# A change to a kernel

A Trainium2 kernel in raw Bass. Each change is traced through the code before it is run; then its result is given, and at the end why.

## The inputs

From the reference program:

~~~python
kernel_name = 'mk_perceiver_d1_seqx_r2_6412f3'
~~~

The reference program's inputs, by name, type and shape:

~~~text
x: float32 [1, 512, 1024]
ctx_512: float32 [1, 8192, 256]
L0_xattn_Wq: float32 [1024, 1024]
L0_xattn_Wkv_expand: float32 [2048, 256]
L0_xattn_Wout: float32 [1024, 1024]
L0_attn_w_gate: float32 [5632, 1024]
L0_attn_norm_gate: float32 [1024]
L0_attn_w_down: float32 [1024, 2816]
L0_attn_norm_down: float32 [2816]
L0_ffn_rms_weight: float32 [1024]
L0_ffn_router_w: float32 [1024, 8]
L0_ffn_w_gate: float32 [8, 1024, 512]
L0_ffn_w_up: float32 [8, 1024, 512]
L0_ffn_w_down: float32 [8, 512, 1024]
L0_ffn_sw_gate: float32 [1024, 512]
L0_ffn_sw_up: float32 [1024, 512]
L0_ffn_sw_down: float32 [512, 1024]
~~~

## The kernel

This version passes the check below. Parts that the changes do not touch are left out, as marked.

~~~python
from contextlib import ExitStack
import concourse.bass as bass
from concourse import mybir
P = 128
TOK, DM, LAT = 512, 1024, 256
NT = TOK // P
KD = DM // P
KL = LAT // P
NH, HD = 16, 64
NPAIR = NH // 2
FB, KB = 2816, 22
GC, GW = 11, 256
NE, FE, KE = 8, 512, 4
NGRP = NE + 1
RAW = 2048
NABS = 2 * GC + GC
NS = 3
R = 160
TAIL_R = R - P
MAXT = NS + NE + (2 * TOK - 1) // R
XT_TILES = MAXT + 2
HEAD = ((0, 0), (0, 1), (0, 2), (1, 0), (1, 1), (1, 2), (0, 3), (1, 3))
BLK0 = NS - 1
GATHER = (XT_TILES - BLK0) * R
DRAM_TILES = MAXT + NT + 2
NZERO = (XT_TILES - NS) * R // (P // 2)
TB = (0, 1)
# ... lines 28 to 34 stand in the diff
YB = ((6, 0), (1, 2), (4, 5), (3, 7))
ZB = (0, 1, 4, 3)
WQA = 6
WARM = 20
HGRP = ((0, 8), (8, 16), (16, 22))
WO_ORDER = (0, 1, 3, 2)
M_FIRST = (2, 3, 4, 5, 0, 1)
LAST = ((8, 0), (8, 1), (9, 0), (9, 1), (10, 0), (10, 1), (8, 2), (8, 3), (9, 2), (9, 3), (10, 2), (10, 3))
DORD = (0, 2, 1, 3, 4, 5, 6, 7, 8, 9, 10)
# ... lines 44 to 50 stand in the diff
SOFF = dict(HBLK)
TBLK = [(0, 0), (1, 512), (3, 896), (2, 1024)]
TOFF = dict(TBLK)
STRIP = 1280
MBLK = ((384, 128, True), (768, 256, True), (1152, 128, True))
f32, f32r, bf16 = mybir.dt.float32, mybir.dt.float32r, mybir.dt.bfloat16
i16, i32, u32 = mybir.dt.int16, mybir.dt.int32, mybir.dt.uint32
ALU, ACT, AX = mybir.AluOpType, mybir.ActivationFunctionType, mybir.AxisListType
def program(nc, x, ctxT, wv, wqk, wo, wbit, n_gate, n_down, n_rms, wrt, wmoe, out, rows_dram):
    es = ExitStack()
    with es:
        sem_names = []
        def sem(name):
            sem_names.append(name)
            return es.enter_context(nc.semaphore(name))
        base = (nc.sbuf_base + 63) // 64 * 64
        class Region:
            def __init__(self, at):
                self.at = at
            def __call__(self, name, shape, dt):
                n = 2 if dt in (bf16, i16) else 4
                for s in shape[1:]:
                    n *= s
                t = nc.alloc_sbuf_tensor_at(name, shape, dt, offset=self.at)
                self.at += (n + 31) // 32 * 32
                assert self.at <= nc.sbuf_usable_end, (name, self.at)
                return t
        keep = Region(base)
        XRES = keep("XRES", [P, NT, DM], f32)
        IDF = keep("IDF", [P, P], f32)
        IDB = keep("IDB", [P, P], bf16)
        MASK = keep("MASK", [P, 2 * P], bf16)
        TRI = keep("TRI", [P, P], bf16)
        ONEB = keep("ONEB", [P, P], bf16)
        ONEF = keep("ONEF", [P, P], f32)
        CST = keep("CST", [P, 4], f32)
        BN = keep("BN", [P, NT, 2, 6], f32)
        MV = keep("MV", [P, NT, 2], f32)
        SM = keep("SM", [P, 128], f32)
        ACCW = keep("ACCW", [P, NABS], f32)
        IOTA8 = keep("IOTA8", [P, 8], f32)
        CNT = keep("CNT", [1, 32], i32)
        SLOT = keep("SLOT", [P, 2, NT], i32)
        RT = keep("RT", [P, 512], f32)
        M0B = keep("M0B", [P, 2, NT, 8], bf16)
        MSB = keep("MSB", [P, NT, 8], bf16)
        I8 = keep("I8", [P, NT, 8], u32)
        BH = keep("BH", [P, NT, 7, 6], f32)
        MVH = keep("MVH", [P, NT, 2], f32)
        AMAX = keep("AMAX", [P, 7, NT], f32)
        SEED = keep("SEED", [P, 4], i32)
        NM = RT[:, 0:8].rearrange("p (a b) -> p a b", a=2)
        RS = RT[:, 8:16].rearrange("p (a b) -> p a b", a=2)
        RSI = RT[:, 16:24].rearrange("p (a b) -> p a b", a=2)
        WS = RT[:, 24:26]
        MC = RT[:, 26:28]
        SW = RT[:, 28:30]
        E1 = RT[:, 32:36].rearrange("p (a b) -> p a b", b=1)
        WT = RT[:, 36:48].rearrange("p (a b) -> p a b", b=NT)
        LG = RT[:, 64:96].rearrange("p (a b) -> p a b", b=8)
        M8 = RT[:, 96:128].rearrange("p (a b) -> p a b", b=8)
        I8F = RT[:, 128:160].rearrange("p (a b) -> p a b", b=8)
        CTF = RT[:, 160:192]
        NEF = RT[:, 192:200]
        AT = RT[:, 200:232].rearrange("p (a b) -> p a b", b=8)
        SLM = RT[:, 232:296].rearrange("p (k t e) -> p k t e", k=2, t=NT)
        SLF = RT[:, 296:304]
        POS = RT[:, 304:344]
        WR = keep("WR", [P, KD, 8], f32)
        start = keep.at
        a = Region(start)
# ... lines 122 to 228 left out
        bank = [BK[i // 3][:, i % 3 * 512:i % 3 * 512 + 512] if i < 6 else BK[i - 4][:, :] for i in range(8)]
        S = {}
        def s(name):
            if name not in S:
                S[name] = sem(name)
            return S[name]
        for n in ("const", "v_eps", "sqrt", "ln",
# ... lines 236 to 241 left out
                  "rnd", "tern_a", "tern", "g_pe", "silu", "h", "hq", "ht_pe", "hqt", "d_pe", "x3", "sh_last",
                  "h3", "h3t_pe", "h3t_a", "h3t_d", "lg_pe", "lgs", "lgt_pe", "pos_rd", "top", "e1", "pos_pe", "cnt", "slots", "scat", "pself", "zero",
# ... lines 244 to 334 left out
        def _(e):
# ... lines 336 to 425 left out
            def group_loads(gi, first):
                for j in (1, 2, 3, 0, 4, 5) if first else range(6):
                    if first and j < 4:
                        e.wait_ge(s("ternd"), DORD.index((10, 5, 6, 7)[j]) + 1)
                    elif first:
# ... lines 431 to 488 left out
        def _(e):
# ... lines 490 to 561 left out
            def newton(n):
# ... lines 563 to 566 left out
                for step in range(3):
# ... lines 568 to 571 left out
                    if step < 2:
# ... lines 573 to 604 left out
        def _(e):
# ... lines 606 to 870 left out
            def second_residual(t):
                for q in range(2):
                    v = XRES[:, t, q * 512:q * 512 + 512]
                    e.wait_ge(s("d_pe"), 2 * t + q + 1)
                    ins = e.scalar_tensor_tensor(out=v, in0=bank[DB[t][q]], scalar=col(8)[:, t:t + 1], in1=v,
                                                 op0=ALU.mult, op1=ALU.add)
                ins.then_inc(s("x3"), 1)
            def split(gi, m, qs=(0, 1)):
                for q in qs:
                    j = 2 * m + q
                    e.wait_ge(s("m_hi"), gi * 6 + (M_FIRST[j] if isinstance(gi, int) and gi == 1 else j) + 1)
                    e.tensor_tensor(WL[m][:, q * RAW:q * RAW + RAW], RC[j][:, :],
                                    WH[m][:, q * RAW:q * RAW + RAW].bitcast(f32), ALU.subtract)\
                        .then_inc(free_c[j], 1)
            def rows_lo(t):
                for q in range(2):
                    e.wait_ge(s("et_hi"), t * 3 + q + 1)
                    e.tensor_tensor(EX[:, 4 * q:4 * q + 4, 1, 0:P], r3(bank[4 + q], 4),
                                    EX[:, 4 * q:4 * q + 4, 0, 0:P].bitcast(f32), ALU.subtract).then_inc(s("et_lo"), 1 + q)
# ... lines 890 to 954 left out
            def shared_tile(t):
                hidden(t)
                rows_lo(t + 1)
            def shared_result(t, n, at=2):
                waits(e, ("y2_pe", n + 2))
                for q in range(2):
                    v = XRES[:, t, q * 512:q * 512 + 512]
                    ins = e.tensor_tensor(v, bank[at + q], v, ALU.add)
                ins.then_inc(s("ys_d"), 1)
            def result(t):
                waits(e, ("y2_pe", t + 1), ("y_st", t * 32 + 32))
                e.tensor_copy(YS[:, 512:1024], bank[AB[1]])
                waits(e, ("ys_a", t + 1))
                for q in range(2):
                    v = XY[YTAIL, q * 512:q * 512 + 512]
                    ins = e.tensor_tensor(v, bank[6 + q][YTAIL, :], v, ALU.add)
                ins.then_inc(s("ys_d"), 1)
            def router_evac(t):
                e.wait_ge(s("h3t_pe"), 2 * t)
                e.tensor_copy(H3T[t][:, 4:8, :], r3(bank[HB3[t][1]], 4)).then_inc(s("h3t_d"), 1)
            def router_rows(t):
                one = slice(t, t + 1)
                tile_stats(e, t, 1e-6)
                e.sem_inc(s("v_eps"), 1)
                veps[0] += 1
                o(e.scalar_tensor_tensor(out=H3[:, t, :], in0=XRES[:, t, :], scalar=col(1)[:, one], in1=NR[:, :],
                                         op0=ALU.add, op1=ALU.mult))
                inv_sqrt(e, col(2)[:, one], col(3)[:, one], col(5)[:, one], veps[0])
                e.sem_inc(s("ln"), 1)
            for n in range(6):
                last_block(n)
                last_stats(n)
                if n == 2:
                    pair_max(3, 0, 2)
            hidden_root(0, 22, 7)
            last_block(6)
            last_block(7)
            last_maximum(4, 0, 8 * GW, 2 * GW, 20)
            last_maximum(5, 0, 10 * GW, GW, 22)
            hidden_scale(0, 6, 6)
            hidden_integers(0, *HGRP[0])
            hidden_integers(0, *HGRP[1])
            down_clamp(1)
            down_clamp(3)
            hidden_integers(0, *HGRP[2])
            last_block(8)
            down_clamp(4)
            for ks in HGRP:
                hidden_integers(1, *ks)
            last_block(9)
            down_clamp(5)
            down_clamp(6)
            down_clamp(7)
            for t in (2, 3):
                block_stats(4, t, 38 + t, 8 * GW, 2 * GW)
            for n in (10, 11):
                last_block(n)
                block_stats(5, LAST[n][1], 32 + n, 10 * GW, GW)
            hidden_root(2, 27, 6)
            pair_max(3, 2, 4)
            down_clamp(8)
            down_clamp(9)
            last_maximum(4, 2, 8 * GW, 3 * GW, 27)
            down_clamp(10)
            hidden_scale(2, 8, 5)
            for ks in HGRP:
                hidden_integers(2, *ks)
            down_scale(0)
            second_residual(0)
            down_scale(2)
            hidden_integers(3)
            e.wait_ge(s("x3"), 1)
            e.wait_ge(s("nr_in"), 16)
            router_rows(0)
            for t in range(1, NT):
# ... lines 1030 to 1039 stand in the diff
            router_evac(3)
            e.wait_ge(s("lg_pe"), 2)
            split(0, 1, (1,))
            split(0, 2, (0,))
            e.wait_ge(s("lg_pe"), NT)
            e.wait_ge(s("zero"), 16 * NZERO)
            e.tensor_copy(HE[0:8, :], bank[7][0:8, :]).then_inc(s("lgs"), 1)
            split(0, 2, (1,))
            e.wait_ge(s("lgt_pe"), 1)
            o(e.tensor_copy(LG[:, :, :], bank[7][:, 0:32].rearrange("p (a b) -> p a b", a=NT)))
            for t in range(NT):
                ins = e.max(M8[:, t, :], LG[:, t, :])
            o(ins)
            for t in range(NT):
                ins = e.max_index(I8[:, t, :], M8[:, t, :], LG[:, t, :])
            o(ins)
            o(e.tensor_copy(I8F[:, :, :], I8[:, :, :]))
            e.tensor_tensor(E1[:, :, :], M8[:, :, 1:2], M8[:, :, 0:1], ALU.subtract).then_inc(s("top"), 1)
            for k in range(2):
                for t in range(NT):
                    ins = e.tensor_scalar(M0B[:, k, t, :], IOTA8[:, :], I8F[:, t, k:k + 1], None, ALU.is_equal)
            o(ins)
            e.tensor_tensor(MSB[:, :, :], M0B[:, 0, :, :], M0B[:, 1, :, :], ALU.add).then_inc(s("slots_m"), 1)
            shared_tile(0)
            e.wait_ge(s("pos_rd"), 1)
            n_e = POS[:, 32:40]
            o(e.memset(CTF[:, :], 0.0))
            o(e.memset(CTF[:, 0:1], float(NS)))
            o(e.memset(CTF[:, 11:12], float(NS)))
            o(e.tensor_copy(NEF[:, :], n_e))
            o(e.tensor_scalar(CTF[:, 1:9], NEF[:, :], float(R), 1.0, ALU.is_gt, ALU.add))
            for k in (2, 3):
                o(e.scalar_tensor_tensor(out=CTF[:, 1:9], in0=NEF[:, :], scalar=float(k * R), in1=CTF[:, 1:9],
                                         op0=ALU.is_gt, op1=ALU.add))
            for k in range(1, NE):
                o(e.tensor_tensor(CTF[:, 11 + k:12 + k], CTF[:, 10 + k:11 + k], CTF[:, k:k + 1], ALU.add))
            o(e.tensor_tensor(CTF[:, 31:32], CTF[:, 18:19], CTF[:, 8:9], ALU.add))
            e.tensor_copy(CNT[:, :], CTF[0:1, :]).then_inc(s("cnt"), 1)
            for t in range(NT):
                ins = e.scalar_tensor_tensor(out=AT[:, t, :], in0=CTF[:, 11:19], scalar=float(R),
                                             in1=POS[:, 8 * t:8 * t + 8], op0=ALU.mult, op1=ALU.add)
            o(ins)
            for k in range(2):
                ins = e.tensor_tensor(SLM[:, k, :, :], AT[:, :, :], M0B[:, k, :, :], ALU.mult)
            o(ins)
            o(e.tensor_reduce(SLF[:, :], SLM[:, :, :, :].rearrange("p k t e -> p (k t) e"), AX.X, ALU.add))
            e.tensor_scalar(SLOT[:, :, :].rearrange("p a b -> p (a b)"), SLF[:, :], float(-BLK0 * R), None, ALU.add)\
                .then_inc(s("slots"), 1)
            e.sem_inc(s("ys_d"), NS - 1)
            e.wait_ge(s("e1"), 1)
            o(e.tensor_scalar(WT[:, 2, :], WT[:, 1, :], 1.0, None, ALU.add))
            o(e.reciprocal(WT[:, 0, :], WT[:, 2, :]))
            o(e.tensor_tensor(WT[:, 1, :], WT[:, 1, :], WT[:, 0, :], ALU.mult))
            hidden(1, HT1H, HT1L)
            rows_lo(2)
            shared_result(0, NS - 1)
            split(1, 2)
            tail_rows(NS, XT0)
            split(1, 0, (0,))
            first_rows_lo()
            hidden_product(NS - 1)
            split(1, 0, (1,))
            e.wait_ge(s("eh"), 2 * NS)
            e.wait_ge(s("rows"), 1)
            hidden_lo(NS - 1, HTKH, HTKL)
            split(1, 1)
            e.sem_inc(s("hsum"), 5 * NS)
            def tile(t):
                gate_sum(t, 0)
                result(t)
                gate_sum(t, 1)
# ... lines 1111 to 1114 left out
            def split_all(gi):
                for m in range(3):
                    split(gi, m)
# ... lines 1118 to 1127 left out
            split(NE + 1, 0)
            result(total)
            split(NE + 1, 1)
            split(NE + 1, 2)
# ... lines 1132 to 1160 left out
        def _(e):
# ... lines 1162 to 1329 left out
            def head_block(n):
# ... lines 1331 to 1333 left out
                elif n == 0:
# ... lines 1335 to 1368 left out
                waits(e, ("g_pe", 32 + n + 2), ("h", 8 + 32 + n - 4 + 1))
                e.activation(SG[n % 4][:, :], bank[last_bank(c, t)][:, 0:GW], ACT.Silu, scale=col(9)[:, t:t + 1])\
                    .then_inc(s("silu"), 1)
            for n in range(12):
                last_block(n)
                if n in (2, 4, 6, 8, 9):
                    rounded_down({2: 1, 4: 3, 6: 4, 8: 5, 9: 6}[n])
            def hidden_t(t, qs=(0, 1, 2)):
                for q in qs:
                    k0, k1 = HGRP[q]
                    e.wait_ge(s("ht_pe"), 3 * t + q + 1)
                    e.activation(HQT[(t + 1) % 2][:, k0:k1, :], r3(bank[HTB[t][q]].bitcast(bf16)[:, 0:P * (k1 - k0)], k1 - k0),
                                 ACT.Copy).then_inc(s("hqt"), 1)
            def split(gi, t0, ms=(0, 1, 2), qs=(0, 1)):
                for m in ms:
                    if t0 is not None:
                        e.wait_ge(s(("gate_pe", "up_pe", "y2_pe")[m]), t0 + 1 if m == 2 else t0 * (2, 4)[m])
                    for q in qs:
                        e.wait_ge(in_c[2 * m + q], gi * 16 + 16)
                        e.activation(WH[m][:, q * RAW:q * RAW + RAW], RC[2 * m + q][:, :], ACT.Copy)\
                            .then_inc(s("m_hi"), 1)
            def router_root(t):
                root(e, col(2)[:, t:t + 1], col(3)[:, t:t + 1])
            def router_scale(t):
                e.wait_ge(s("ln"), t + 2)
                e.activation(H3[:, t, :], H3[:, t, :], ACT.Copy, scale=col(5)[:, t:t + 1]).then_inc(s("h3"), 1)
            def router_rows(t):
                router_root(t)
                router_scale(t)
            def router_evac(t):
                e.wait_ge(s("h3t_pe"), 2 * t - 1)
                e.activation(H3T[t][:, 0:4, :], r3(bank[HB3[t][0]], 4), ACT.Copy).then_inc(s("h3t_a"), 1)
            e.wait_ge(s("rnd_d"), RORD.index(3) + 1)
            hidden_t(0, (0, 1))
            rounded_down(7)
            hidden_t(0, (2,))
            e.wait_ge(s("ternd"), DORD.index(3) + 1)
            hidden_t(1)
            rounded_down(8)
            rounded_down(9)
            rounded_down(10)
            hidden_t(2)
            router_root(0)
            hidden_t(3)
            router_scale(0)
            router_rows(1)
            split(0, None, (0,))
            router_rows(2)
            def rows_hi(t):
                for q in range(2):
                    e.wait_ge(s("et_pe"), t * 2 + q + 1)
                    e.activation(EX[:, 4 * q:4 * q + 4, 0, 0:P], r3(bank[4 + q], 4), ACT.Copy).then_inc(s("et_hi"), 1 + q)
            def first_rows_hi():
                e.wait_ge(s("et_lo"), NS * 3 + 1)
                e.activation(EX[:, :, 0, P:R], XT0[:, :, :], ACT.Copy).then_inc(s("et_hi"), 1)
                for q in range(2):
                    e.wait_ge(s("et_pe"), NS * 2 + q + 1)
                    e.activation(XH0[:, 4 * q:4 * q + 4, :], r3(bank[TB_FIRST[q]], 4), ACT.Copy).then_inc(s("x_in1"), 1)
                e.wait_ge(s("up_pe"), NS * 4)
                for q in range(2):
                    e.wait_ge(s("et_lo"), NS * 3 + 2 + q)
                    e.activation(EX[:, 4 * q:4 * q + 4, 0, 0:P], r3(bank[TB_FIRST[q]], 4), ACT.Copy).then_inc(s("et_hi"), 1)
            def routed_hi(t, at=TB):
                for q in range(2):
                    e.wait_ge(s("et_pe"), t * 2 + q + 1)
                    e.activation(EX[:, 4 * q:4 * q + 4, 0, 0:P], r3(bank[at[q]], 4), ACT.Copy).then_inc(s("et_hi"), 1)
                e.wait_ge(s("et_lo"), t * 3 + 1)
                e.activation(EX[:, :, 0, P:R], XT[:, :, :], ACT.Copy).then_inc(s("et_hi"), 1)
            e.wait_ge(s("d_pe"), 2 * NT)
            split(0, None, (1,), (0,))
# ... lines 1439 to 1450 stand in the diff
                waits(e, ("y2_pe", t + 1), ("y_st", t * 32 + 32), ("et_lo", t * 3 + 3))
                e.activation(YS[:, 0:512], bank[AB[0]], ACT.Copy)
                for q in range(2):
                    ins = e.activation(XY[YTAIL, q * 512:q * 512 + 512], bank[6 + q][XTAIL, :], ACT.Copy)
                ins.then_inc(s("ys_a"), 1)
            def hidden(t, n, hi=HTH):
                e.wait_ge(s("gate_pe"), t * 2 + 2)
                e.activation(SI[:, :], bank[0], ACT.Silu).then_inc(s("gate_a"), 3)
                if n == NS - 1:
                    split(1, NS, (0,))
                    first_rows_hi()
                for q in range(2):
                    e.wait_ge(s("ht2_pe"), n * 2 + q + 1)
                    e.activation(hi[:, 2 * q:2 * q + 2, :], r3(bank[6 + q][:, 0:256], 2), ACT.Copy)\
                        .then_inc(s("ht_hi"), 1)
                if n < NS - 1:
                    rows_hi(t + 1)
            def tile(t):
                result(t)
                for q in range(2):
                    waits(e, ("gate_pe", t * 2 + q + 1))
                    e.activation(SR[:, 2 * q:2 * q + 2, :], routed_columns(2 * q, 2, 1), ACT.Copy)\
                        .then_inc(s("gate_a"), 1)
                for q in range(2):
                    ks = slice(2 * q, 2 * q + 2)
                    waits(e, ("hsum", t * 5 + q + 1))
                    ins = e.activation(SR[:, ks, :], SR[:, ks, :], ACT.Silu)
                ins.then_inc(s("gate_a"), 1)
                for q in range(2):
                    ks = slice(2 * q, 2 * q + 2)
                    e.wait_ge(s("eh"), t * 2 + q + 1)
                    e.activation(HX[:, ks, 0:R], SR[:, ks, :], ACT.Copy).then_inc(s("ht_hi"), 1)
                routed_hi(t + 1)
            hidden(0, 0)
            e.wait_ge(s("top"), 1)
            e.activation(WT[:, 1, :], E1[:, :, :].rearrange("p a b -> p (a b)"), ACT.Exp).then_inc(s("e1"), 1)
            hidden(1, 1, HT1H)
            split(1, NS, (2,))
            e.wait_ge(s("rows"), 1)
            hidden(NS - 1, NS - 1, HTKH)
            e.sem_inc(s("ys_a"), NS)
            split(1, NS, (1,))
            e.wait_ge(s("ys_d"), NS)
            e.wait_ge(s("ht_lo"), 2 * NS)
            e.wait_ge(s("cnt"), 1)
            with e.Fori(1, NE) as gi:
                n, t0 = group_of(e, gi)
                with e.Fori(0, n) as i:
                    tile(t0 + i)
                split(gi + 1, t0 + n)
            n, t0 = group_of(e, NE)
            with e.Fori(0, n) as i:
                tile(t0 + i)
            total = e.value_load(CNT[0:1, 31:32], min_val=NS + NE, max_val=MAXT)
            split(NE + 1, total, (0,))
            split(NE + 1, total, (1,), (0,))
            result(total)
            split(NE + 1, total, (1,), (1,))
            split(NE + 1, total, (2,))
            hidden(total, NS)
        @blk.tensor
        def _(e):
            e.sem_inc(s("g_pe"), 1)
            def values_first(q):
                cs = slice(q * 512, q * 512 + 512)
                for n, (A, B) in enumerate(((CTH, WVH), (CTL, WVH), (CTH, WVL))):
                    e.wait_ge(*((s("wv_hi"), q + 1), (s("ct_lo"), 1), (s("wv_lo"), q + 1))[n])
                    for t in range(NT):
                        e.matmul(bank[VB[q][t]], A[:, 0, t * P:t * P + P], B[:, 0, cs], start=n == 0, stop=False)
            def values_rest(q):
# ... lines 1521 to 1591 left out
            def attend(c, more):
# ... lines 1593 to 1595 left out
                for n, (V1, P1, h) in enumerate(((VH, PTH, 0), (VL, PTH, 0), (VH, PTH, 1), (VL, PTH, 1),
# ... lines 1597 to 1599 left out
                    elif n > 3:
# ... lines 1601 to 1667 left out
                    e.wait_ge(s("xq"), t + 1)
                if n in (0, 3):
                    e.wait_ge(s("tern"), 2 * c + 2)
                gate_block(TG[c], 4 * c + t, t)
            for c in (2, 3):
                e.wait_ge(s("tern_a"), 2 * c - 2)
                for t in range(NT):
                    e.wait_ge(s("h"), 9 + HEAD.index((c - 2, t)))
                    gate_block(gate_buffer(c), 4 * (c % 2) + t, t)
            for c in range(4, 8):
                gate_group(c, c % 2, gate_buffer(c), "tern", 2 * c - 2)
            for c, t in LAST:
                if t == 0:
                    e.wait_ge(s("tern"), 2 * c - 2)
                e.wait_ge(s("h"), 4 * c + t + 1)
                gate_block(gate_buffer(c), last_bank(c, t), t)
            def hidden_t(t, qs=(0, 1, 2)):
                for q in qs:
                    k0, k1 = HGRP[q]
                    e.wait_ge(s("hq"), 3 * t + q + 1 if t < 3 else 10)
                    if HTW[t][q] is not None:
                        e.wait_ge(s("hqt"), HTW[t][q])
                    for k in range(k0, k1):
                        m = e.transpose(bank[HTB[t][q]].bitcast(bf16)[:, (k - k0) * P:(k - k0 + 1) * P],
                                        HQ[:, k * P:k * P + P], IDB[:, :])
                    m.then_inc(s("ht_pe"), 1)
            def down_part(t, q, k0, k1):
                for k in range(k0, k1):
                    m = e.matmul(bank[DB[t][q]], HQT[(t + 1) % 2][:, k, :],
                                 (TD1[:, k, :] if k < 16 else TD2[:, k - 16, :])[:, q * 512:q * 512 + 512],
                                 start=k == 0, stop=k == KB - 1)
                if k1 == KB:
                    m.then_inc(s("d_pe"), 1)
            def down_ready(i):
                e.wait_ge(s("ternd"), DORD.index(i) + 1)
            e.wait_ge(s("h"), 8 + 32 + LAST.index((8, 3)) + 1)
            hidden_t(0, (0, 1))
            e.wait_ge(s("hqt"), 1)
            down_ready(1)
            down_part(0, 0, 0, 6)
            hidden_t(0, (2,))
            down_ready(3)
            down_part(0, 0, 6, 8)
            down_part(0, 1, 0, 8)
            hidden_t(1)
            for q in range(2):
                e.wait_ge(s("h"), 8 + 32 + LAST.index((9, 2 + q)) + 1)
                down_part(1, q, 0, 8)
            for k0, i in ((8, 5), (12, 7)):
                down_ready(i)
                for q in range(2):
                    down_part(0, q, k0, k0 + 4)
            e.wait_ge(s("hqt"), 5)
            for q in range(2):
                down_part(1, q, 8, 16)
            down_ready(9)
            for q in range(2):
                down_part(0, q, 16, 20)
            down_ready(10)
            for q in range(2):
                down_part(0, q, 20, KB)
            down_part(1, 0, 16, KB)
            hidden_t(2, (0,))
            down_part(1, 1, 16, KB)
            e.wait_ge(s("h"), 8 + 44)
            hidden_t(2, (1, 2))
            e.wait_ge(s("x3"), 1)
            for g, ks in enumerate(HGRP):
                e.wait_ge(s("hqt"), 7 + g)
                down_part(2, 0, *ks)
# ... lines 1738 to 1753 stand in the diff
                    m.then_inc(s("h3t_pe" if t else "et_pe"), 1)
            def logits(t):
                e.wait_ge(s("h3t_a"), t + 2)
                if t:
                    e.wait_ge(s("h3t_d"), t)
                for k in range(KD):
                    m = e.matmul(bank[7][0:8, t * P:t * P + P], WR[:, k, :], H3T[t][:, k, :],
                                 start=k == 0, stop=k == KD - 1)
                m.then_inc(s("lg_pe"), 1)
            def logits_t():
                e.wait_ge(s("lgs"), 1)
                for t in range(NT):
                    m = e.transpose(bank[7][:, 8 * t:8 * t + 8], HE[0:8, t * P:t * P + P], IDF[0:8, 0:8])
                m.then_inc(s("lgt_pe"), 1)
            def ranks():
                e.wait_ge(s("slots_m"), 1)
                for t in range(NT):
                    for u in range(t + 1):
                        e.matmul(bank[7][:, 64 + 8 * t:72 + 8 * t], (TRI if u == t else ONEB)[:, :], MSB[:, u, :],
                                 start=u == 0, stop=u == t)
                for t in range(NT):
                    m = e.matmul(bank[7][:, 96:104], ONEB[:, :], MSB[:, t, :], start=t == 0, stop=t == NT - 1)
                m.then_inc(s("pos_pe"), 1)
            def rows_t(q, rows, at=(4, 5)):
                for k in range(4):
                    cs = slice((4 * q + k) * P, (4 * q + k + 1) * P)
                    m = e.transpose(bank[at[q]][:, k * P:k * P + P], rows[:, cs], IDF[:, :])
                m.then_inc(s("et_pe"), 1)
            def routed_rows(t, at=TB):
                waits(e, ("e_in", t * 32 + 32))
                for q in range(2):
# ... lines 1785 to 1798 stand in the diff
                e.wait_ge(free_c[2], 1)
                for k in range(KD):
                    if k == 4:
                        e.wait_ge(free_c[3], 1)
                    e.matmul(bank[1], EX[:, k, 1, 0:P], WH[1][:, k * FE:k * FE + FE], start=k == 0, stop=False)
                e.wait_ge(s("ys_d"), NS)
                routed_rows(NS, TB_FIRST)
                e.wait_ge(s("cnt"), 1)
                tiles_first.append(e.value_load(CNT[0:1, 1:2], min_val=1, max_val=NT))
                for k in range(KD):
                    e.matmul(bank[1], EX[:, k, 0, 0:P], WH[1][:, k * FE:k * FE + FE], start=False, stop=False)
                    m = e.matmul(bank[1], EX[:, k, 0, 0:P], WL[1][:, k * FE:k * FE + FE], start=False, stop=k == KD - 1)
                m.then_inc(s("up_pe"), 4)
            def tile(t, n, gi):
                more = n < NS
                waits(e, ("et_hi", t * 3 + 3), (free_c[0], gi + 1))
                if not more:
                    waits(e, ("et_lo", t * 3 + 3))
                for m in range(2):
                    if m and n == NS - 1:
                        last_up()
                        continue
                    for q in range(2):
                        if m or q:
                            waits(e, (free_c[2 * m + q], gi + 1))
                        highs(e, bank[m], [(EX[:, k, 0, 0:P], WH[m][:, k * FE:k * FE + FE], WL[m][:, k * FE:k * FE + FE])
                                           for k in range(4 * q, 4 * q + 4)], q == 0)
                        if n == 0:
                            routing((m, q))
                    e.wait_ge(s("et_lo"), t * 3 + 3)
                    lows(e, bank[m], [(EX[:, k, 1, 0:P], WH[m][:, k * FE:k * FE + FE]) for k in range(KD)])\
                        .then_inc(s(("gate_pe", "up_pe")[m]), (2, 4)[m])
                    if n == 0:
                        routing((m, 2))
                if n < NS - 1:
                    rows_t(0, H3[:, n + 1, :])
                elif not more:
                    waits(e, ("ys_a", t + 1), ("ys_d", t + 1), (free_c[4], gi + 1), (free_c[5], gi + 1))
                    kept_result(HT1H, HT1L, 2)
                if n == 0:
                    ranks()
                for h in range(2):
                    e.wait_ge(s("eh"), t * 2 + h + 1)
                    if h == 1 and n == 0:
                        e.wait_ge(s("pos_rd"), 1)
                    for k in (2 * h, 2 * h + 1):
                        m = e.transpose(bank[6 + h][:, k % 2 * P:k % 2 * P + P], HE[:, k * P:k * P + P], IDF[:, :])
                    m.then_inc(s("ht2_pe"), 1)
                if not more:
                    last_result(t)
                elif n < NS - 1:
                    rows_t(1, H3[:, n + 1, :])
                    if n == 0:
                        waits(e, ("ht_hi", 2), (free_c[4], 1), (free_c[5], 1))
                    first_result(n)
            def gate_halves():
                for f in range(2):
                    for k in range(KD):
                        at = slice(k * FE + f * P, k * FE + f * P + P)
                        e.matmul(bank[GBK[f]][:, 0:2 * R], WH[0][:, at], EX[:, k, :, :].rearrange("p a b -> p (a b)"),
                                 start=k == 0, stop=False)
                for f in range(2):
                    for k in range(4):
                        at = slice(k * FE + f * P, k * FE + f * P + P)
                        e.matmul(bank[GBK[f]][:, 0:R], WL[0][:, at], EX[:, k, 0, :], start=False, stop=False)
            def gate_rest():
                for f in range(2):
                    for k in range(4, KD):
                        at = slice(k * FE + f * P, k * FE + f * P + P)
                        mm = e.matmul(bank[GBK[f]][:, 0:R], WL[0][:, at], EX[:, k, 0, :], start=False, stop=k == KD - 1)
                mm.then_inc(s("gate_pe"), 1)
            def routed_tile(t, gi):
                waits(e, ("et_lo", t * 3 + 3), (free_c[0], gi + 1), ("m_hi", gi * 6 + 2))
                gate_halves()
                waits(e, (free_c[1], gi + 1))
                gate_rest()
                for m in range(2):
                    if m:
                        waits(e, (free_c[2], gi + 1), (free_c[3], gi + 1))
                    for f in range(2 - 2 * m, KE):
                        if m and f % 2 == 0:
                            waits(e, ("hsum", t * 5 + f // 2 + 1))
                        for k in range(KD):
                            at = slice(k * FE + f * P, k * FE + f * P + P)
                            if k == KD - 1:
                                e.matmul(bank[GBK[f]][:, 0:R], WL[m][:, at], EX[:, k, 0, :], start=False, stop=False)
                            mm = e.matmul(bank[GBK[f]][:, 0:2 * R], WH[m][:, at],
                                          EX[:, k, :, :].rearrange("p a b -> p (a b)"), start=k == 0, stop=k == KD - 1)
                            if k < KD - 1:
                                e.matmul(bank[GBK[f]][:, 0:R], WL[m][:, at], EX[:, k, 0, :], start=False, stop=False)
                        if m:
                            mm.then_inc(s("up_pe"), 1)
                        elif f % 2:
                            mm.then_inc(s("gate_pe"), 1)
                waits(e, ("hsum", t * 5 + 3))
                routed_rows(t + 1)
                waits(e, ("ys_a", t + 1), ("ys_d", t + 1), (free_c[4], gi + 1), (free_c[5], gi + 1))
                for h in range(2):
                    waits(e, ("ht_hi", t * 2 + h + 1))
                    for q in range(2):
                        highs(e, bank[AB[q]], [(HX[:, k, 0:P], WH[2][:, down_at(k, q)], WL[2][:, down_at(k, q)])
                                               for k in (2 * h, 2 * h + 1)], h == 0)
                e.wait_ge(s("ht_lo"), t * 2 + 2)
                for q in range(2):
                    lows(e, bank[AB[q]], [(HX[:, k, R + TAIL_R:2 * R], WH[2][:, down_at(k, q)]) for k in range(KE)])
                for q in range(2):
                    for k in range(KE):
                        if k:
                            e.matmul(bank[6 + q][XTAIL, :], HX[:, k, P:R], WL[2][:, down_at(k, q)], start=False, stop=False)
                        mm = e.matmul(bank[6 + q][0:2 * TAIL_R, :], HX[:, k, P:R + TAIL_R], WH[2][:, down_at(k, q)],
                                      start=k == 0, stop=k == KE - 1)
                        if k == 0:
                            e.matmul(bank[6 + q][XTAIL, :], HX[:, k, P:R], WL[2][:, down_at(k, q)], start=False, stop=False)
                mm.then_inc(s("y2_pe"), 1)
            def first_result(q):
                for h in range(2):
                    highs(e, bank[2 + q], y_high(h, q), h == 0)
                if q == 0:
                    e.wait_ge(s("ht_lo"), 2)
                m = lows(e, bank[2 + q], y_low(q))
                if q:
                    m.then_inc(s("y2_pe"), 1)
            def down_at(k, q):
                return slice(k * DM + q * 512, k * DM + q * 512 + 512)
            def y_high(h, q, hi=HTH):
                return [(hi[:, k, :], WH[2][:, down_at(k, q)], WL[2][:, down_at(k, q)]) for k in (2 * h, 2 * h + 1)]
            def y_low(q, lo=HTL):
                return [(lo[:, k, :], WH[2][:, down_at(k, q)]) for k in range(KE)]
            def kept_result(hi, lo, to):
                for q in range(2):
                    for h in range(2):
                        highs(e, bank[to + q], y_high(h, q, hi), h == 0)
                    m = lows(e, bank[to + q], y_low(q, lo))
                m.then_inc(s("y2_pe"), 1)
            def last_result(t):
                kept_result(HTKH, HTKL, 4)
                waits(e, ("ys_d", t + 2), ("ht_hi", t * 2 + 2))
                for q in range(2):
                    for h in range(2):
                        highs(e, bank[2 + q], y_high(h, q), h == 0)
                    if q == 0:
# ... lines 1940 to 1947 stand in the diff
            e.wait_ge(s("et_hi"), NS * 3 + 3)
            e.wait_ge(s("m_hi"), 10)
            with e.Fori(0, tiles_first[0]) as i:
                routed_tile(i + NS, 1)
            with e.Fori(2, NE) as gi:
                n, t0 = group_of(e, gi)
                with e.Fori(0, n) as i:
                    routed_tile(t0 + i, gi)
            n, t0 = group_of(e, NE)
            with e.Fori(0, n) as i:
                routed_tile(t0 + i, NE)
            total = e.value_load(CNT[0:1, 31:32], min_val=NS + NE, max_val=MAXT)
            tile(total, NS, NE + 1)
def kernel(**inputs):
    import numpy as np
    import concourse.bacc as bacc
    from concourse.bass_utils import run_bass_kernel_spmd
    g = {k: np.asarray(v) for k, v in inputs.items()}
    def chunks(wt, n_out):
        k, o = wt.shape
        return wt.reshape(k // P, P, o // n_out, n_out).transpose(2, 1, 0, 3)
    def halves(a):
        n, p, w = a.shape
        return a.reshape(n, p, w // RAW, RAW).transpose(0, 2, 1, 3).reshape(-1, p, RAW)
    wkv = g["L0_xattn_Wkv_expand"]
    wq_c = chunks(g["L0_xattn_Wq"].T, P).reshape(NPAIR, P, KD * P)
    wk_c = chunks(wkv[:DM].T, P).reshape(NPAIR, P, KL * P)
    wg = g["L0_attn_w_gate"]
    gate_up = np.concatenate([wg[:FB].T.reshape(DM, GC, 1, GW), wg[FB:].T.reshape(DM, GC, 1, GW)], axis=2)
    gate_c = halves(chunks(gate_up.reshape(DM, 2 * FB), 2 * GW).reshape(GC, P, KD * 2 * GW))
    down_c = g["L0_attn_w_down"].T.reshape(GC, 2, P, DM).transpose(0, 2, 1, 3).reshape(GC, P, RAW)
    def expert(wgate, wup, wdown):
        def rows(a, k):
            return a.reshape(k, P, -1).transpose(1, 0, 2).reshape(1, P, 2 * RAW)
        return [halves(rows(wgate, KD)), halves(rows(wup, KD)), halves(rows(wdown, KE))]
    moe = expert(g["L0_ffn_sw_gate"], g["L0_ffn_sw_up"], g["L0_ffn_sw_down"])
    for k in range(NE):
        moe += expert(g["L0_ffn_w_gate"][k], g["L0_ffn_w_up"][k], g["L0_ffn_w_down"][k])
    arrays = {
        "x": g["x"][0],
        "ctxT": g["ctx_512"][0, :TOK].T.reshape(KL, P, TOK).transpose(1, 0, 2),
        "wv": wkv[DM:].T.reshape(KL, P, DM).transpose(1, 0, 2).reshape(P, RAW),
        "wqk": np.concatenate([wq_c[:, :, :4 * P], wk_c, wq_c[:, :, 4 * P:]], axis=2),
        "wo": g["L0_xattn_Wout"].T.reshape(4, 2, P, DM).transpose(0, 2, 1, 3).reshape(4, P, RAW),
        "wbit": np.concatenate([gate_c, down_c], axis=0),
        "n_gate": g["L0_attn_norm_gate"], "n_down": g["L0_attn_norm_down"], "n_rms": g["L0_ffn_rms_weight"],
        "wrt": g["L0_ffn_router_w"].reshape(KD, P, NE).transpose(1, 0, 2),
        "wmoe": np.concatenate(moe, axis=0),
    }
    arrays = {k: np.ascontiguousarray(v) for k, v in arrays.items()}
    nc = bacc.Bacc("TRN2", target_bir_lowering=False, num_devices=1)
    args = [nc.dram_tensor(n, v.shape, mybir.dt.from_np(v.dtype), kind="ExternalInput").ap()
            for n, v in arrays.items()]
    out = nc.dram_tensor("out", (TOK, DM), f32, kind="ExternalOutput").ap()
    rows = nc.dram_tensor("rows", (DRAM_TILES * R, DM), f32, kind="Internal").ap()
    program(nc, *args, out, rows)
    r = run_bass_kernel_spmd(nc, [arrays], core_ids=[0])
    return r.results[0]["out"].reshape(1, TOK, DM)
~~~

## The check

Each version is built for the chip and then run in the instruction-level simulator with its race detector on. The run must end, and the outputs must be finite and agree with the reference within bounds. A version can fail by a data race, a semaphore race, a deadlock, NaN or inf, wrong values, a read of memory that it has not written, or a refusal by the build. The simulator fills memory that was never written with NaN and refuses most reads of bytes that still belong to an earlier tile.

## Change 1, to the kernel above

~~~diff
--- before.py
+++ after.py
@@ -28,7 +28,7 @@
 TB_FIRST = (2, 5)
 GBK = (0, 1, 3, 4)
 AB = (2, 5)
-HB3 = ((4, 5), (6, 1), (2, 3), (6, 1))
+HB3 = ((4, 5), (2, 3), (1, 6), (2, 3))
 VB = ((6, 7, 0, 1), (2, 3, 4, 5))
 WO_SLOTS = (4, 3, 0, 2)
 WO_IN = (6, 8, 9, 8)
@@ -44,7 +44,7 @@
 RORD = (0, 2, 1, 3, 4, 5, 6, 7, 8, 9, 10)
 HTB = ((2, 3, 2), (2, 3, 2), (2, 3, 4), (5, 4, 2))
 HTW = ((None, None, 1), (3, 2, 4), (6, 5, None), (None, 9, 7))
-DB = ((0, 1), (6, 7), (0, 1), (2, 3))
+DB = ((0, 1), (6, 7), (0, 1), (6, 7))
 MAGIC = 12582912.0
 RSQRT0 = 1597463007
 HBLK = [(3, 0), (2, 512), (0, 896), (1, 1024)]
@@ -1030,10 +1030,11 @@
                 if t == NT - 1:
                     split(0, 0)
                 second_residual(t)
+                if t == NT - 1:
+                    rows_lo(0)
+                    router_evac(1)
                 e.wait_ge(s("x3"), t + 1)
                 router_rows(t)
-            rows_lo(0)
-            router_evac(1)
             router_evac(2)
             e.wait_ge(s("lg_pe"), 1)
             split(0, 1, (0,))
@@ -1439,12 +1440,12 @@
             rows_hi(0)
             for q in range(2):
                 e.activation(H3T[0][:, 4 * q:4 * q + 4, :], r3(bank[HB3[0][q]], 4), ACT.Copy).then_inc(s("h3t_a"), 1)
-            router_root(3)
             router_evac(1)
             split(0, None, (1,), (1,))
+            router_evac(2)
+            router_root(3)
+            split(0, None, (2,), (0,))
             router_scale(3)
-            router_evac(2)
-            split(0, None, (2,), (0,))
             router_evac(3)
             split(0, None, (2,), (1,))
             def result(t):
@@ -1738,16 +1739,19 @@
             hidden_t(3)
             down_part(2, 1, 0, KB)
             e.wait_ge(s("hqt"), 12)
+            e.wait_ge(s("x3"), 2)
             for q in range(2):
                 down_part(3, q, 0, KB)
             def router_t(t):
                 e.wait_ge(s("h3"), t + 1)
-                if t in (1, 2):
-                    e.wait_ge(s("x3"), t + 2)
+                if t == 1:
+                    e.wait_ge(s("x3"), 3)
                 elif t == 3:
                     e.wait_ge(s("h3t_a"), 3)
                     e.wait_ge(s("h3t_d"), 1)
                 for q in range(2):
+                    if t == 2 and q == 1:
+                        e.wait_ge(s("x3"), 4)
                     for k in range(4):
                         m = e.transpose(bank[HB3[t][q]][:, k * P:k * P + P],
                                         H3[:, t, (4 * q + k) * P:(4 * q + k + 1) * P], IDF[:, :])
@@ -1785,14 +1789,16 @@
                     rows_t(q, XG, at)
             def routing(step):
                 if step == (0, 0):
+                    router_t(2)
                     logits(0)
                 elif step == (0, 1):
                     logits(1)
+                elif step == (0, 2):
                     router_t(3)
-                elif step == (0, 2):
                     logits(2)
+                elif step == (1, 0):
                     logits(3)
-                elif step == (1, 0):
+                elif step == (1, 1):
                     logits_t()
             tiles_first = []
             def last_up():
@@ -1940,8 +1946,8 @@
                         waits(e, ("ht_lo", t * 2 + 2))
                     m = lows(e, bank[2 + q], y_low(q))
                     m.then_inc(s(("y2_pe", "sh_last")[q]), 1)
-            for t in range(NT - 1):
-                router_t(t)
+            router_t(0)
+            router_t(1)
             e.sem_inc(s("y2_pe"), NS)
             for t in range(NS):
                 tile(t, t, 0)
~~~

### Trace

1. Hunks, in the diff's order.
- `HB3`: tile 1 moves to banks (2, 3), tile 2 to (1, 6), tile 3 to (2, 3).
- `DB[3]`: (2, 3) becomes (6, 7).
- Vector: `rows_lo(0)` and `router_evac(1)` move between `second_residual(3)` and `router_rows(3)`.
- Scalar: `router_evac(2)` goes ahead of `router_root(3)`; `split(0, None, (2,), (0,))` goes ahead of `router_scale(3)`.
- TensorE: a new wait `x3` >= 2 before `down_part(3, ...)`. `router_t(1)` waits `x3` >= 3, and `router_t(2)` waits `x3` >= 4 before its second half.
- `routing`: `router_t(2)` runs in (0,0), `router_t(3)` and `logits(2)` in (0,2), `logits(3)` in (1,0), `logits_t` in (1,1). Only `router_t(0)` and `router_t(1)` precede the tiles.

2. Does `down_part(3)` overwrite tile 1's down result in banks 6 and 7? Their reader is `second_residual(1)`, which brings `x3` to 2, and `e.wait_ge(s("x3"), 2)` stands directly in front. That residual needs `d_pe` >= 4, from down work already issued. It also follows `router_rows(0)`, which is fed by `router_root(0)`, ahead of scalar `hidden_t(3)`. No cycle arises.

3. `router_t(0)` writes banks 4 and 5. Their last readers are scalar `hidden_t(3)` evacuations, covered by `hqt` >= 12.
`router_t(1)` writes 2 and 3. Bank 2 was `HTB[3][2]` (`hqt` 12) and bank 3 `HTB[2][1]` (an earlier count), and `DB[3]` no longer uses them. Its `x3` >= 3 also frees banks 0 and 1 after `second_residual(2)`, before tile 0's gate writes bank 0.

4. `router_t(2)`, first half, writes bank 1, free since `x3` 3. The second half writes bank 6, which `second_residual(3)` reads; that one increments `x3` to 4 and the wait for 4 sits at `q == 1`. Bank 7 has the same reader, and `logits(0)` writes it next on the same queue, after that wait.

5. When does bank 1 become the up accumulator? At m = 1, after `logits(2)` in (0,2). `h3t_a` reads 2 after H3T[0], 3 after scalar evac 1, 4 after evac 2. `logits(2)` waits `h3t_a` >= 4 and `h3t_d` >= 2, so scalar has left bank 1 and vector bank 6.
`router_t(3)` rewrites 2 and 3 after `h3t_a` >= 3 and `h3t_d` >= 1, which are evac 1 on both engines. `first_result(0)` uses 2 after `logits(3)` (`h3t_a` >= 5, `h3t_d` >= 3).

6. Counts on `h3t_pe`: tile 1 gives 1, 2; tile 2 gives 3, 4; tile 3 gives 5, 6. Scalar waits 2t-1 = 1, 3, 5 and vector 2t = 2, 4, 6, each for its own half. The tile order on the queue is still 1, 2, 3, so no wait is met by another tile's increment.

7. Deadlock, walked from tile 0.
- TensorE waits `et_hi` 3 (scalar `rows_hi(0)`) and `free_c[0]` 1 (vector `split(0, 0)`, before `second_residual(3)`).
- (0,0): `h3` 3 comes from scalar `router_rows(2)`, before `rows_hi(0)`; `x3` 4 comes from `second_residual(3)`, needing `d_pe` 8, already issued. `logits(0)` needs `h3t_a` 2.
- (0,1): `h3t_a` 3 and `h3t_d` 1 come from evac 1, which needs only `router_t(1)`.
- `et_lo` 3 comes from `rows_lo(0)`, which needs only `rows_hi(0)`.
- (0,2): `h3` 4 needs scalar `router_scale(3)`. That needs `router_root(3)`, behind `router_evac(2)`, which needs `router_t(2)` from (0,0): issued. Vector `router_rows(3)` follows `router_evac(1)`, so it is not blocked.

8. Later part of tile 0. m = 1, q = 0 needs `free_c[2]`: vector `split(0, 1, (0,))` after `lg_pe` 1, met by `logits(0)`. `logits(3)` in (1,0) needs `h3t_d` 3 from vector `router_evac(3)`, which follows that split and needs `h3t_pe` 6. For q = 1, `free_c[3]` follows `lg_pe` 2. `logits_t` needs `lgs`; vector gets there after `lg_pe` 4 and `split(0, 2, (0,))`, which needs `m_hi` 5 from the moved scalar split. Every wait points backwards.

9. `rows_lo(0)` reads banks 4 and 5, and scalar reads the same banks for H3T[0] right after `rows_hi(0)`. Are the two reads ordered? Previously `rows_lo(0)` followed `router_rows(3)`, whose `inv_sqrt` appears to need `router_root(3)`, placed after the H3T[0] copies. The body of `inv_sqrt` is left out.
Now `rows_lo(0)` waits only `et_hi` >= 1 and >= 2. Half 0 on bank 4 may meet the H3T copy of bank 4, and half 1 the copy of bank 5. No printed semaphore separates them.
No bytes are written there, so values stay right in either order. The Trainium skill's PSUM page does say that ScalarE and VectorE reads of one bank and quadrant collide on silicon, reads against reads included. Whether the check counts two reads as a bank conflict is not shown. This stays an open risk.

10. Is bank 4 rewritten too soon? `rows_t(0, H3[:, 1, :])` comes after `et_lo` 3 and after `logits(0)` took `h3t_a` 2. Both readers are done.

11. Moved scalar split: WH[2]'s first half is now written before `ln` 5 has been seen. If WH[2] shares bytes with something that vector `router_rows(3)` reads, such as NR, that would race. The layout lines are left out, so nothing is claimed. The down weights and HQT are covered by the earlier `d_pe` >= 2*NT.
Vector's early H3T[1] write has the same unseen layout; scalar's half has the same `h3t_pe` gate.

12. Do WL writes overtake H3T reads? `split(0, 1, (0,))` still follows `lg_pe` 1, `(1,)` follows `lg_pe` 2, and `split(0, 2, (1,))` follows `lg_pe` 4. The logits order 0, 1, 2, 3 is unchanged, so these counts name the same tiles.
`logits_t` overwrites bank 7 after `lgs`, whose copy of bank 7 came after `lg_pe` 4.

13. Weighing. Every rewritten bank has a wait that names its last reader, counts match, and no cycle was found. The risks left are the unordered reads of banks 4 and 5 by two engines, which would be B if the check counts reads, and the unseen layout under the moved split. The riskiest new access is `router_t(2)` writing bank 6, closed by `e.wait_ge(s("x3"), 4)`. The forecast leans to a pass, with the read-read conflict as the first rival.

Verdict before the run: it passes the check (chance of passing: 60 in 100).

### Result

The version failed with a data race.

~~~text
PsumBankConflict: PSUM bank conflict (core 0): DVE READ(BK3) and the earlier Activation READ(BK3) both use PSUM bank 4, partitions 0-31, and nothing orders them: the earlier instruction is Activation instruction #278 and engine DVE is only synchronized with Activation instructions through #276.
Prior Instruction I-2987 : ACT Activation out=[dt.float32@H3T0_172_set:[[1024, 128], [1, 512]]] in=[dt.float32@BK3_set+512:[[1536, 128], [1, 512]], 0, 1, 0] func=ActivationFunctionType.Copy  update:S[h3t_a]++1
Current Instruction I-1811 : DVE TensorTensor wait:S[et_hi]>=1 out=[dt.float32r@EX_148_set+160:[[2560, 128], [320, 4], [1, 128]]] in=[dt.float32@BK3_set+512:[[1536, 128], [1, 512]], dt.float32@EX_148_set:[[2560, 128], [320, 4], [1, 128]]] op=AluOpType.subtract  update:S[et_lo]++1
~~~

## Trying a fix

Step 9 found it: DVE I-1811 is `rows_lo(0)`'s first half, waiting only `et_hi` >= 1, and Activation I-2987 is the bank-4 H3T[0] copy. The second half repeats this on bank 5. Waiting for `h3t_a` >= 2 covers both copies and keeps the early placement.

~~~diff
--- before.py
+++ after.py
@@ -1032,4 +1032,5 @@
                 second_residual(t)
                 if t == NT - 1:
+                    e.wait_ge(s("h3t_a"), 2)
                     rows_lo(0)
                     router_evac(1)
~~~

Both H3T[0] copies increment `h3t_a` by one, so count 2 puts them before either subtraction of `rows_lo(0)`. Later increments come from the same scalar queue, after the counted ones. The copies follow `rows_hi(0)` and need nothing from `rows_lo(0)`, so no cycle forms. The remaining risk is the unseen layout under the earlier H3T[1] write and the moved WH[2] split, which this race may have hidden. A pass is more likely. Chance of passing: 80 in 100.

The patched version passed the check.

The run confirms that the wait removes the conflict and that no other fault the check looks for stood behind it; the patched version was not run on a chip. The patch cures the fault and keeps every move of the change. It gives up one harmless overlap: the bank 4 subtraction now also waits for the bank 5 copy. No hunk was tested alone.

## Why change 1 failed

The rule is the one that step 9 cites from the Trainium skill's PSUM page: two engines on one bank and quadrant at once collide, reads against reads included. Both reads follow `rows_hi(0)`, itself an earlier scalar read of these banks, but that does not order the two against each other.

Before the change `rows_lo(0)` stood after `router_rows(3)`, whose `inv_sqrt` likely waited for scalar `router_root(3)`, which came after the copies; its body is not printed.

By that page a run on a chip goes wrong too if the two reads overlap in time: `PSUM_COLLISION`, status 1004, and mostly wrong data for the readers.

The trace in hindsight. Step 9 found the pair and that no printed semaphore separates it, but added: "No bytes are written there, so values stay right in either order." The PSUM page it cited says that colliding readers mostly get wrong data, so that sentence holds only where one read ends before the other begins; where the two overlap on a chip, the values need not stay right. The step left open whether the check counts two reads, and the run settles that it does.

Step 13 then ranked this below a pass and called `router_t(2)` writing bank 6 the "riskiest new access". That is false: that access was ordered by its wait, and the moved `rows_lo(0)` was the one at fault.

Step 10's "Both readers are done" holds for the later overwrite but says nothing of the readers against each other. Steps 2, 4 and 6 hold, and the patched version keeps the moves that they traced.

To carry over. When an access to a PSUM bank is moved, list the other engines' accesses to the same bank and quadrants, reads included, and name the wait that keeps each of them apart from it; on trn2 two reads by different engines collide there if they overlap in time.
